# A change to a kernel

A Trainium2 kernel in raw Bass. Each change is traced through the code before it is run; then its result is given, and at the end why.

## The inputs

From the reference program:

~~~python
kernel_name = 'mk_macaron_d1_jaxref_r8_5de910'
_drawn_inputs = setup_inputs
def setup_inputs(seed: int=0):
    np.random.seed(seed)
    _w = jnp.asarray
    def _L0_attn_setup():
        import jax, jax.numpy as jnp
        import numpy as np
        BATCH, SEQ, D_MODEL, STATE_DIM = (8, 256, 128, 128)
        def _cayley_circulant_eigenvalues(a_params, n):
            half_n = n // 2
            a_full = jnp.zeros((n,), dtype=a_params.dtype)
            a_full = a_full.at[1:half_n].set(a_params[:half_n - 1])
            a_full = a_full.at[half_n + 1:].set(-a_params[:half_n - 1][::-1])
            omega = jnp.fft.fft(a_full).imag
            w2 = omega * omega
            denom = 1.0 + w2
            return ((1.0 - w2) / denom + 1j * (-2.0 * omega / denom)).astype(jnp.complex64)
        key = jax.random.key(seed)
        k1, k2, k3, k4 = jax.random.split(key, 4)
        u = jax.random.normal(k1, (BATCH, SEQ, D_MODEL), dtype=jnp.float32)
        a_params = jax.random.normal(k2, (STATE_DIM // 2,), dtype=jnp.float32) * 0.1
        B_w = jax.random.normal(k3, (STATE_DIM, D_MODEL), dtype=jnp.float32) / np.sqrt(D_MODEL).astype(np.float32)
        C_w = jax.random.normal(k4, (D_MODEL, STATE_DIM), dtype=jnp.float32) / np.sqrt(STATE_DIM).astype(np.float32)
        D = jnp.zeros((D_MODEL,), dtype=jnp.float32)
        return {'u': u, 'a_params': a_params, 'B_w': B_w, 'C_w': C_w, 'D': D}
    _L0_attn_in = _L0_attn_setup()
    def _L0_ffn_setup():
        import jax, jax.numpy as jnp
        import numpy as np
        B, S, D = (4, 256, 128)
        E = 8
        F = 512
        T = B * S
        CAP = 160
        key = jax.random.key(seed)
        k1, k2, k3, k4 = jax.random.split(key, 4)
        inputs = jax.random.normal(k1, (B, S, D), dtype=jnp.float32)
        gate_w = jax.random.normal(k2, (D, E), dtype=jnp.float32) / np.sqrt(D)
        w1 = jax.random.normal(k3, (E, D, F), dtype=jnp.float32) / np.sqrt(D)
        w2 = jax.random.normal(k4, (E, F, D), dtype=jnp.float32) / np.sqrt(F)
        return {'inputs': inputs, 'gate_w': gate_w, 'w1': w1, 'w2': w2}
    _L0_ffn_in = _L0_ffn_setup()
    _d = {'L0_attn_u': _L0_attn_in['u'], 'L0_attn_a_params': _L0_attn_in['a_params'], 'L0_attn_B_w': _L0_attn_in['B_w'], 'L0_attn_C_w': _L0_attn_in['C_w'], 'L0_attn_D': _L0_attn_in['D'], 'L0_ffn_gate_w': _L0_ffn_in['gate_w'], 'L0_ffn_w1': _L0_ffn_in['w1'], 'L0_ffn_w2': _L0_ffn_in['w2']}
    _x0 = _d['L0_attn_u']
    _d['L0_attn_u'] = jax.random.normal(jax.random.fold_in(jax.random.key(seed), 1), (8, 512, 128), dtype=_x0.dtype)
    del _x0
    return _d
def setup_inputs(seed=0):
    import zlib
    import numpy as np
    out = dict(_drawn_inputs(seed))
    spreads = {'L0_attn_D': (0.0, 0.8)}
    factors = {}
    for name, (base, spread) in spreads.items():
        noise = np.random.default_rng([zlib.crc32(name.encode()), seed]).standard_normal(out[name].shape)
        drawn = base * np.exp(spread * noise) if base else spread * noise
        out[name] = jnp.asarray(drawn.astype(out[name].dtype))
    for name, factor in factors.items():
        out[name] = (out[name] * factor).astype(out[name].dtype)
    return out
~~~

## The kernel

This version passes the check below. Parts that the changes do not touch are left out, as marked.

~~~python
import concourse.bass as bass
from concourse import mybir
from contextlib import ExitStack
def macaron_moe_ssm_kernel(nc, x_in, x_turned, a_params, b_w, c_w_turned, d_skip, gate_w, w1, w2, const_early, const_late, out):
    F32, F16, BF16, I32, U32 = (mybir.dt.float32, mybir.dt.float16, mybir.dt.bfloat16, mybir.dt.int32,
                                mybir.dt.uint32)
    ALU, ACT, AX = mybir.AluOpType, mybir.ActivationFunctionType, mybir.AxisListType.X
    NB, SEQ, D = x_in.shape
    E, _, F = w1.shape
    P = 128
    T = NB * SEQ
    TB = SEQ // P
    NT = T // P
    CAP = 160
    SLOTS = E * CAP
    NS = SLOTS // P
    FC = F // P
    HC = FC // 2
    Q = 32
    NQ = SLOTS // Q
    PIECES = [[(0, NB // 2), (NB // 2, NB)], [(0, 3), (3, 6), (6, NB)]]
    HALF = NT // 2
    SKIP = 2.0 * T
    EPS = 1e-5
    ctx = ExitStack()
    with ctx:
        def sb(name, shape, dt=F32):
            return ctx.enter_context(nc.sbuf_tensor(name, shape, dt))
        def sem(name):
            return ctx.enter_context(nc.semaphore(name))
        bank = [ctx.enter_context(nc.psum_tensor(f"bank{i}", [P, 512], F32)) for i in range(8)]
        ce = sb("ce", [P, const_early.shape[1]])
        cl = sb("cl", [P, const_late.shape[1]])
        at = [0]
        def part(n):
            at[0] += n
            return ce[:, at[0] - n:at[0]]
        ident, center, sines = part(P), part(P), part(P)
        tri_less_one, rev, iota_q, iota_nq, token1 = part(P), part(E), part(Q), part(NQ), part(NT)
        basis_in, basis_out, basis_turned = cl[:, 0:2 * P], cl[:, 2 * P:3 * P], cl[:, 3 * P:4 * P]
        tri_bf = sb("tri_bf", [P, P], BF16)
        ones_bf = sb("ones_bf", [P, P], BF16)
        restart = [[sb(f"restart{n}_{k}", [P, E, (b1 - b0) * TB], BF16) for k, (b0, b1) in enumerate(PIECES[n])]
                   for n in range(2)]
        eps = sb("eps", [P, 1])
        par = sb("par", [P // 2, 1])
# ... lines 47 to 49 left out
        gate = sb("gate", [P, E])
        gate_c = sb("gate_c", [P, Q])
        w1s = sb("w1s", [P, E, F])
        w2s = sb("w2s", [P, E, FC, D])
        xt = sb("xt", [P, T])
        x1 = sb("x1", [P, NT, D])
        x2 = sb("x2", [P, NT, D])
        xT = sb("xT", [P, 2, SEQ])
        lgT = sb("lgT", [P, 2, SEQ])
        top = sb("top", [P, NT])
        is_top = sb("is_top", [P, NT, E])
        key = sb("key", [P, NT, E])
        top_key = sb("top_key", [P, NT])
        chosen = [[sb(f"chosen{n}_{k}", [P, E, (b1 - b0) * TB], BF16) for k, (b0, b1) in enumerate(PIECES[n])]
                  for n in range(2)]
# ... lines 65 to 69 left out
        slot_f = sb("slot_f", [P, NT])
        slot_i = sb("slot_i", [P, NT], I32)
        split_i = sb("split_i", [P, 2, NT], I32)
        split_f = sb("split_f", [P, 2, NT])
        hot_place = sb("hot_place", [P, NT, Q], F16)
        hot_quad = sb("hot_quad", [P, NT, NQ], F16)
        hot_tok = sb("hot_tok", [P, NT, NQ], F16)
        found = sb("found", [Q, 2, NQ])
        unfilled = sb("unfilled", [Q, NQ])
        tok_lo = sb("tok_lo", [Q, NQ])
# ... lines 80 to 100 left out
        st = sb("st", [P, SEQ + 1])
# ... lines 102 to 120 left out
        x1_dram = nc.dram_tensor("x1_scratch", [T, D], F32, kind="Internal").ap()
        x_rows = x_in.rearrange("b s d -> (b s) d")
        out_rows = out.rearrange("b s d -> (b s) d")
        def tiles(rows, b):
            return rows[b * SEQ:(b + 1) * SEQ, :].rearrange("(c p) d -> p c d", p=P)
        d_early, d_late, d_gate, d_par, d_bw, d_cw, d_dsk = (sem(f"d_{n}") for n in
                                                             ("early", "late", "gate", "par", "bw", "cw", "dsk"))
        d_w1 = [sem(f"d_w1_{i}") for i in range(2)]
        d_w2 = [sem(f"d_w2_{i}") for i in range(2)]
        d_xt = [sem(f"d_xt{b}") for b in range(NB)]
        d_x1 = [sem(f"d_x1_{b}") for b in range(NB)]
# ... lines 132 to 135 left out
        pool_set, pool_chain, dve_chain = sem("pool_set"), sem("pool_chain"), sem("dve_chain")
        set_ps, set_sb = sem("set_ps"), sem("set_sb")
        gate_ps, gate_sb, omega_ps, tables = sem("gate_ps"), sem("gate_sb"), sem("omega_ps"), sem("tables")
        xT_ps, xT_sb, logits = sem("xT_ps"), sem("xT_sb"), sem("logits")
        lgT_ps, lgT_sb = sem("lgT_ps"), sem("lgT_sb")
        def piece(n, k):
            return n * len(PIECES[0]) + k
        marked, ranked, rank_read, hot, placed, indexed = (sem(n) for n in ("marked", "ranked", "rank_read", "hot",
                                                                            "placed", "indexed"))
# ... lines 145 to 150 left out
        def experts_before(j):
            return -(-(j + 1) * P // CAP)
        def tiles_before(e):
            return -(-(e + 1) * CAP // P)
        pe_steps = [(s[0], int(s[1])) for s in
                    "i0 i1 u0 i2 i3 u1 d0 l0 l1 l2 i4 i5 u2 l3 d1 i6 i7 u3 l4 l5 d2 i8 i9 u4 l6 l7 l8 l9 d3".split()]
        dve_steps = [(s[0], int(s[1])) for s in "i0 i1 i2 i3 i4 i5 i6 i7 d0 i8 i9 d1 l0 d2 d3".split()]
        pe_out = dve_out = 0
        for e in range(4, E + 1):
            if e < E:
# ... lines 161 to 174 left out
        def _(sp):
            for b in range(NB):
                sp.dma_start(xt[:, b * SEQ:(b + 1) * SEQ], x_turned[:, b * SEQ:(b + 1) * SEQ]).then_inc(d_xt[b], 16)
            for i in range(2):
                h = slice(i * E // 2, (i + 1) * E // 2)
                sp.dma_start(w1s[:, h, :], w1[h].rearrange("e d f -> d e f")).then_inc(d_w1[i], 16)
                for e in range(i * E // 2, (i + 1) * E // 2):
                    sp.dma_start(w2s[:, e, :, :], w2[e].rearrange("(c p) d -> p c d", p=P)).then_inc(d_w2[i], 16)
            sp.dma_start(x1_dram, x_rows).then_inc(d_fill, 16)
            sp.wait_ge(d_fill, 16)
            sp.wait_ge(d_scatter, 16 * NS)
            for b in range(NB):
                sp.dma_start(x1[:, b * TB:(b + 1) * TB, :], tiles(x1_dram, b)).then_inc(d_x1[b], 16)
            for b in range(NB):
                sp.wait_ge(x2_r, b + 1)
                sp.dma_start(tiles(out_rows, b), x2[:, b * TB:(b + 1) * TB, :]).then_inc(d_out, 16)
            sp.wait_ge(d_out, 16 * NB)
            sp.wait_ge(d_scatter, 16 * NS * 2)
        @block.gpsimd
        def _(pool):
            links = [0]
            def link(ins):
                links[0] += 1
                ins.then_inc(pool_chain, 1)
                pool.wait_ge(pool_chain, links[0])
            nc.gpsimd.memset(ones_bf[:, :], 1.0)
            nc.gpsimd.memset(eps[:, :], EPS)
            for n in range(2):
                for mask in restart[n]:
                    link(nc.gpsimd.memset(mask[:, :, :], 1.0))
                    nc.gpsimd.memset(mask[:, :, 0:1], 0.0)
            pool.wait_ge(d_early, 16)
            nc.gpsimd.tensor_copy(tri_bf[:, :], tri_less_one).then_inc(pool_set, 1)
            nc.gpsimd.memset(xg[:, :, :], 0.0).then_inc(pool_set, 1)
            def gather(n):
                pool.wait_ge(indexed, n + 1)
                pool.wait_ge(pool_set, 2)
                if n == 1:
                    pool.wait_ge(d_out, 16 * NB)
                    pool.wait_ge(row_sb, NS)
                for j in range(NS):
                    pool.indirect_dma_start(xg[:, j, :], None, (x_rows, out_rows)[n],
                                            bass.IndirectOffsetOnAxis(ap=tok[:, j:j + 1], axis=0),
                                            bounds_check=T - 1, oob_is_err=False).then_inc(d_gather[j], 16)
# ... lines 219 to 243 left out
            def turn_back(b):
                pool.wait_ge(vq_sb, b + 1)
                if b >= 1:
                    pool.wait_ge(z_r, b)
                nc.gpsimd.tensor_tensor(vb[:, :], vq[:, :], st[:, 0:SEQ], ALU.mult).then_inc(vb_r, 1)
# ... lines 249 to 264 left out
        @block.scalar
        def _(act):
            act.dma_start(gate[:, :], gate_w).then_inc(d_gate, 16)
            act.dma_start(ce[:, :], const_early).then_inc(d_early, 16)
            act.dma_start(par[:, :], a_params.rearrange("(n o) -> n o", o=1)).then_inc(d_par, 16)
            act.dma_start(bw[:, :], b_w).then_inc(d_bw, 16)
            act.dma_start(cwT[:, :], c_w_turned).then_inc(d_cw, 16)
            act.dma_start(dsk[:, :], d_skip.partition_broadcast(P)).then_inc(d_dsk, 16)
            act.dma_start(cl[:, :], const_late).then_inc(d_late, 16)
            act.wait_ge(pool_set, 1)
            nc.scalar.activation(gsd[:, 0:1], eps[:, 0:1], ACT.Sqrt)
            for k in range(len(PIECES[0])):
                act.wait_ge(lgT_ps, k + 1)
                nc.scalar.copy(lgT[:, k, :], bank[2 + k][:, :]).then_inc(lgT_sb, 1)
            act.wait_ge(set_ps, 1)
            nc.scalar.copy(g1[:, :], bank[4][:, 0:P])
            nc.scalar.copy(g2[:, :], bank[4][:, P:2 * P])
            nc.scalar.copy(bt[:, :], bank[6][:, 0:2 * P]).then_inc(tables, 1)
            def copy_xT(b):
                act.wait_ge(xT_ps, b + 1)
                if b >= 2:
                    act.wait_ge(logits, len(PIECES[0]) + b - 1)
                nc.scalar.copy(xT[:, b % 2, :], bank[1][:, :]).then_inc(xT_sb, 1)
            def slots(n):
                def slot_in(j):
                    act.wait_ge(slotT_ps, n * NS + j + 1)
                    nc.scalar.copy(xcT[:, j * P:(j + 1) * P],
                                   bank[j % 2][:, 0:P]).then_inc(slotT_sb, 1)
                def relu(e):
                    for half in range(2):
                        act.wait_ge(h_ps, n * 2 * E + 2 * e + half + 1)
                        if e >= 2:
                            act.wait_ge(eo_ps, n * E + e - 1)
                        nc.scalar.activation(hT[:, e % 2, half * HC:(half + 1) * HC, :],
                                             bank[4 + half][:, 0:HC * CAP]
                                             .rearrange("p (c s) -> p c s", c=HC), ACT.Relu).then_inc(h_sb, 1)
                for kind, i in pe_steps:
                    if kind == "i":
                        slot_in(i)
                        if i == NS - 1:
                            act.wait_ge(gvar, n + 1)
                            nc.scalar.activation(gsd[:, :], gmv[:, :, 1], ACT.Sqrt, bias=eps[:, 0:1]).then_inc(gsd_r, 1)
                    elif kind == "u":
                        relu(i)
                        if i == 4:
                            act.wait_ge(lg_r, n + 1)
                            nc.scalar.activation(pe_[:, :, :], lg[:, :, :], ACT.Exp).then_inc(pe_r, 1)
# ... lines 312 to 345 left out
        def _(dve):
            links = [0]
            def link(ins):
                links[0] += 1
                ins.then_inc(dve_chain, 1)
                dve.wait_ge(dve_chain, links[0])
            V = nc.vector
# ... lines 353 to 365 left out
            def powers(first, last):
                for level in range(first, last):
                    m = 1 << level
                    V.tensor_scalar(tmp[:, 0, 0:m], st[:, 1:m + 1], st[:, m:m + 1], None, ALU.mult)
                    link(V.tensor_scalar(tmp[:, 1, 0:m], ct[:, 1:m + 1], st[:, m:m + 1], None, ALU.mult))
                    V.scalar_tensor_tensor(ct[:, m + 1:2 * m + 1], ct[:, 1:m + 1], ct[:, m:m + 1], tmp[:, 0, 0:m],
                                           ALU.mult, ALU.subtract)
                    link(V.scalar_tensor_tensor(st[:, m + 1:2 * m + 1], st[:, 1:m + 1], ct[:, m:m + 1],
                                                tmp[:, 1, 0:m], ALU.mult, ALU.add))
            def mark(n, k):
                b0, b1 = PIECES[n][k]
                nb, wd = b1 - b0, (b1 - b0) * TB
                ts = slice(b0 * TB, b1 * TB)
                def by_batch(a):
                    return a.rearrange("p (b c) e -> p b c e", c=TB)
                def over_experts(a):
                    return by_batch(a.unsqueeze(2).broadcast_to([P, wd, E]))
                if n == 0:
                    lt = bank[2 + k % 2][:, 0:TB * nb * Q].rearrange("p (c b q) -> p b c q", b=nb, q=Q)[:, :, :, 0:E]
                    dve.wait_ge(logits, k + 1)
                else:
                    lt = by_batch(bank[2 + k % 2][:, 0:wd * E].rearrange("p (t e) -> p t e", e=E))
                    dve.wait_ge(logits, len(PIECES[0]) + b1)
                link(V.reduce_max(top[:, ts].rearrange("p (b c) -> p b c", c=TB), lt, axis=AX))
                link(V.tensor_tensor(by_batch(is_top[:, ts, :]), lt, over_experts(top[:, ts]), ALU.is_equal))
                link(V.tensor_tensor(key[:, ts, :], is_top[:, ts, :], rev.unsqueeze(1).broadcast_to([P, wd, E]), ALU.mult))
                link(V.reduce_max(top_key[:, ts], key[:, ts, :], axis=AX))
                link(V.tensor_tensor(chosen[n][k][:, :, :].rearrange("p e t -> p t e"), key[:, ts, :],
                                     top_key[:, ts].unsqueeze(2).broadcast_to([P, wd, E]), ALU.is_equal))
                V.tensor_tensor_scan(counted[n][k][:, :, :].rearrange("p e t -> p (e t)"),
                                     restart[n][k][:, :, :].rearrange("p e t -> p (e t)"),
                                     chosen[n][k][:, :, :].rearrange("p e t -> p (e t)"), 0.0,
                                     ALU.mult, ALU.add).then_inc(marked, 1)
            def make_hot(n, k):
# ... lines 400 to 410 left out
                V.tensor_scalar(split_i[:, 0, ts], slot_i[:, ts], Q - 1, None, ALU.bitwise_and)
                link(V.tensor_scalar(split_i[:, 1, ts], slot_i[:, ts], Q.bit_length() - 1, None, ALU.logical_shift_right))
                link(V.tensor_copy(split_f[:, :, ts], split_i[:, :, ts]))
                link(V.tensor_tensor(hot_quad[:, ts, :], split_f[:, 1, ts].unsqueeze(2).broadcast_to([P, wd, NQ]),
                                     iota_nq.unsqueeze(1).broadcast_to([P, wd, NQ]), ALU.is_equal))
                V.tensor_tensor(hot_place[:, ts, :], split_f[:, 0, ts].unsqueeze(2).broadcast_to([P, wd, Q]),
                                iota_q.unsqueeze(1).broadcast_to([P, wd, Q]), ALU.is_equal)
                V.tensor_tensor(hot_tok[:, ts, :], hot_quad[:, ts, :],
                                token1[:, ts].unsqueeze(2).broadcast_to([P, wd, NQ]), ALU.mult).then_inc(hot, 1)
            def index(n):
                dve.wait_ge(placed, n + 1)
                link(V.tensor_copy(found[:, :, :], bank[7][0:Q, 0:2 * NQ].rearrange("p (a t) -> p a t", a=2)))
                V.tensor_tensor(tok_lo[:, :], found[:, 0, :], found[:, 1, :], ALU.add)
# ... lines 424 to 432 left out
            def slots(n):
                def slot_in(j):
                    dve.wait_ge(d_gather[j], 16 * (n + 1))
                    link(V.bn_stats(gstat[:, j, :], xg[:, j, :]))
                    link(V.bn_aggr(gmv[:, j, :], gstat[:, j, :]))
                    ins = V.tensor_scalar(xc[:, j, :], xg[:, j, :], gmv[:, j, 0:1], None, ALU.subtract)
                    ins.then_inc(centered, 1)
                    if j == NS - 1:
                        V.memset(om[:, 0:1], 0.0).then_inc(gvar, 1)
                def half_prob():
                    dve.wait_ge(gsd_r, n + 1)
                    link(V.reciprocal(grs[:, :], gsd[:, :]))
                    dve.wait_ge(slot_logits, n + 1)
                    link(V.tensor_tensor(lg[:, :, :], bank[2][:, 0:NS * E].rearrange("p (t e) -> p t e", e=E),
                                         grs[:, :].unsqueeze(2).broadcast_to([P, NS, E]), ALU.mult))
                    link(V.reduce_max(lgx[:, :], lg[:, :, :], axis=AX))
                    V.tensor_tensor(lg[:, :, :], lg[:, :, :], lgx[:, :].unsqueeze(2).broadcast_to([P, NS, E]),
                                    ALU.subtract).then_inc(lg_r, 1)
                def half_prob_end():
                    dve.wait_ge(pe_r, n + 1)
                    link(V.reduce_sum(psm[:, :], pe_[:, :, :], axis=AX))
                    link(V.reciprocal(prc[:, :], psm[:, :]))
                    link(V.scalar_tensor_tensor(gscale[:, :], grs[:, :], 0.5, prc[:, :], ALU.mult, ALU.mult))
                ended = False
                for kind, i in dve_steps:
                    if kind == "i":
                        slot_in(i)
                    elif kind == "l":
                        half_prob()
                    elif kind == "d":
                        dve.wait_ge(eo_ps, n * E + i + 1)
                        V.tensor_copy(eoT[:, i * CAP:(i + 1) * CAP], bank[6 + i % 2][:, 0:CAP]).then_inc(eo_sb, 1)
                        if n == 0 and 5 <= i < 8:
                            powers(i + 1, i + 2)
                    else:
                        if not ended:
                            half_prob_end()
                            ended = True
                        dve.wait_ge(row_ps, n * NS + i + 1)
                        V.scalar_tensor_tensor(xnew[:, i, :], bank[2 + i % 2][:, 0:P],
                                               gscale[:, i:i + 1], xg[:, i, :], ALU.mult, ALU.add).then_inc(row_sb, 1)
            powers(0, 3)
            dve.wait_ge(pool_set, 1)
            for k in range(len(PIECES[0])):
                mark(0, k)
                make_hot(0, k)
# ... lines 479 to 533 left out
        @block.tensor
        def _(pe):
            M = nc.tensor.matmul
            pe.wait_ge(d_early, 16)
            pe.wait_ge(d_gate, 16)
            M(bank[5][:, 0:E], center, gate[:, :], start=True, stop=True).then_inc(gate_ps, 1)
            pe.wait_ge(d_par, 16)
            M(bank[7][:, 0:1], sines[0:P // 2, :], par[:, :], start=True, stop=True).then_inc(omega_ps, 1)
            def turn_x2(b):
                pe.wait_ge(x2_r, b + 1)
                if b >= 1:
                    pe.wait_ge(xT_sb, b)
                for c in range(TB):
                    ins = nc.tensor.transpose(bank[1][:, c * P:(c + 1) * P], x2[:, b * TB + c, :], ident)
                ins.then_inc(xT_ps, 1)
            def gate_turned(k):
                b0, b1 = PIECES[0][k]
                for b in range(b0, b1):
                    pe.wait_ge(d_xt[b], 16)
                    ins = M(bank[2 + k][(b - b0) * Q:(b - b0 + 1) * Q, :], gate_c[:, :], xt[:, b * SEQ:(b + 1) * SEQ],
                            start=True, stop=True)
                ins.then_inc(lgT_ps, 1)
            def turn_logits(k):
                pe.wait_ge(lgT_sb, k + 1)
                for c in range(TB):
                    ins = nc.tensor.transpose(bank[2 + k][:, c * P:(c + 1) * P], lgT[:, k, c * P:(c + 1) * P], ident)
                ins.then_inc(logits, 1)
            def gate_x2(b):
                k = [b0 <= b < b1 for b0, b1 in PIECES[1]].index(True)
                pe.wait_ge(xT_sb, b + 1)
                if k >= 2 and b == PIECES[1][k][0]:
                    pe.wait_ge(rank_read, piece(1, k - 2) + 1)
                for c in range(TB):
                    t = (b - PIECES[1][k][0]) * TB + c
                    ins = M(bank[2 + k % 2][:, t * E:(t + 1) * E], xT[:, b % 2, c * P:(c + 1) * P], gate_c[:, 0:E],
                            start=True, stop=True)
                ins.then_inc(logits, 1)
            def rank(n, k):
                wd = (PIECES[n][k][1] - PIECES[n][k][0]) * TB
                pe.wait_ge(marked, piece(n, k) + 1)
                q = bank[2 + k % 2][:, 0:wd * E].rearrange("p (e t) -> p e t", e=E)
                for before in range(k):
                    last = (PIECES[n][before][1] - PIECES[n][before][0]) * TB - 1
                    M(q, ones_bf[:, :], counted[n][before][:, :, last:last + 1].broadcast_to([P, E, wd]),
                      start=(before == 0), stop=False)
                M(q, ones_bf[:, :], counted[n][k][:, :, :], start=(k == 0), stop=False)
                M(q, tri_bf[:, :], chosen[n][k][:, :, :], start=False, stop=True).then_inc(ranked, 1)
            def place(n, k):
                pe.wait_ge(hot, piece(n, k) + 1)
                for t in range(PIECES[n][k][0] * TB, PIECES[n][k][1] * TB):
                    h = t // HALF
                    ins = M(bank[7][0:Q, h * NQ:(h + 1) * NQ], hot_place[:, t, :], hot_tok[:, t, :],
                            start=(t % HALF == 0), stop=(t % HALF == HALF - 1))
                if k == len(PIECES[n]) - 1:
                    ins.then_inc(placed, 1)
            def slots(n):
                for kind, i in pe_steps:
                    if kind == "i":
                        pe.wait_ge(centered, n * NS + i + 1)
                        if i >= 2:
                            pe.wait_ge(slotT_sb, n * NS + i - 1)
                        nc.tensor.transpose(bank[i % 2][:, 0:P], xc[:, i, :], ident)\
                            .then_inc(slotT_ps, 1)
                    elif kind == "l":
                        pe.wait_ge(slotT_sb, n * NS + i + 1)
                        pe.wait_ge(indexed, n + 1)
                        ins = M(bank[2][:, i * E:(i + 1) * E], xcT[:, i * P:(i + 1) * P], gate[:, :], start=True, stop=True)
                        if i == NS - 1:
                            ins.then_inc(slot_logits, 1)
                    elif kind == "u":
                        if n == 0 and i % (E // 2) == 0:
                            pe.wait_ge(d_w1[i // (E // 2)], 16)
                        pe.wait_ge(slotT_sb, n * NS + tiles_before(i))
                        for half in range(2):
                            if i >= 1:
                                pe.wait_ge(h_sb, n * 2 * E + 2 * (i - 1) + half + 1)
                            for c in range(HC):
                                ch = half * HC + c
                                ins = M(bank[4 + half][:, c * CAP:(c + 1) * CAP],
                                        w1s[:, i, ch * P:(ch + 1) * P], xcT[:, i * CAP:(i + 1) * CAP],
                                        start=True, stop=True)
                            ins.then_inc(h_ps, 1)
                    elif kind == "d":
                        if n == 0 and i % (E // 2) == 0:
                            pe.wait_ge(d_w2[i // (E // 2)], 16 * (E // 2))
                        pe.wait_ge(h_sb, n * 2 * E + 2 * i + 2)
                        if i >= 2:
                            pe.wait_ge(eo_sb, n * E + i - 1)
                        for c in range(FC):
                            ins = M(bank[6 + i % 2][:, 0:CAP], w2s[:, i, c, :], hT[:, i % 2, c, :],
                                    start=(c == 0), stop=(c == FC - 1))
                        ins.then_inc(eo_ps, 1)
                    else:
                        pe.wait_ge(eo_sb, n * E + min(E, experts_before(i)))
                        if i == 0:
                            pe.wait_ge(lg_r, n + 1)
                        if i >= 2:
                            pe.wait_ge(row_sb, n * NS + i - 1)
                        nc.tensor.transpose(bank[2 + i % 2][:, 0:P], eoT[:, i * P:(i + 1) * P], ident)\
                            .then_inc(row_ps, 1)
            pe.wait_ge(gate_sb, 1)
            gate_turned(0)
            gate_turned(1)
            turn_logits(0)
            turn_logits(1)
            pe.wait_ge(pool_set, 1)
            rank(0, 0)
            pe.wait_ge(d_late, 16)
            pe.wait_ge(d_bw, 16)
            pe.wait_ge(d_cw, 16)
            M(bank[6][:, 0:2 * P], bw[:, :], basis_in, start=True, stop=True)
            M(bank[4][:, 0:P], basis_out, cwT[:, :], start=True, stop=True)
            M(bank[4][:, P:2 * P], basis_turned, cwT[:, :], start=True, stop=True).then_inc(set_ps, 1)
            place(0, 0)
            rank(0, 1)
            place(0, 1)
            pe.wait_ge(tables, 1)
            slots(0)
            def turn_u(b):
                pe.wait_ge(u_r, b + 1)
                if b >= 1:
                    pe.wait_ge(uT_sb, b)
                for c in range(TB):
                    ins = nc.tensor.transpose(bank[0][:, c * P:(c + 1) * P], u[:, b % 2, c, :], ident)
                ins.then_inc(uT_ps, 1)
            def read_out(b):
                pe.wait_ge(zc_r, b + 1)
                pe.wait_ge(zs_r, b + 1)
                if b >= 1:
                    pe.wait_ge(x2_r, b)
                for c in range(TB):
                    cs = slice(c * P, (c + 1) * P)
                    M(bank[6][:, cs], zc[:, b % 2, cs], g1[:, :], start=True, stop=False)
                    ins = M(bank[6][:, cs], zs[:, b % 2, cs], g2[:, :], start=False, stop=True)
                ins.then_inc(y_ps, 1)
            pe.wait_ge(row_sb, NS)
            turn_u(0)
            for i in range(NB + 2):
                if i < NB:
                    pe.wait_ge(uT_sb, i + 1)
                    if i >= 1:
                        pe.wait_ge(va_r, i)
                        pe.wait_ge(vq_sb, i)
                    M(bank[4][:, :], bt[:, 0:P], uT[:, i % 2, :], start=True, stop=True)
                    M(bank[5][:, :], bt[:, P:2 * P], uT[:, i % 2, :], start=True, stop=True).then_inc(v_ps, 1)
                if 0 <= i - 1 < NB:
                    read_out(i - 1)
                if i + 1 < NB:
                    turn_u(i + 1)
                for k, (_, b1) in enumerate(PIECES[1][:-1]):
                    if i == b1 + 2:
                        rank(1, k)
                    if i == b1 + 3:
                        place(1, k)
                if 0 <= i - 2 < NB:
                    gate_x2(i - 2)
                if 0 <= i - 1 < NB:
                    turn_x2(i - 1)
            rank(1, len(PIECES[1]) - 1)
            place(1, len(PIECES[1]) - 1)
            slots(1)
def shape_constants(np, P, E, NQ, NT):
    n = np.arange(P)
    eye = np.eye(P)
    k = np.arange(P) % (P // 2)
    rows = np.arange(1, P + 1)
    sines = -2.0 * np.sin(2 * np.pi * ((rows[:, None] * k[None, :]) % P) / P)
    sines[P // 2 - 1:, :] = 0.0
    early = np.concatenate([
        eye, eye - 1.0 / P, sines,
        (n[:, None] <= n[None, :]).astype(float) - 1.0,
        np.tile(E - np.arange(E), (P, 1)), np.tile(np.arange(32), (P, 1)), np.tile(np.arange(NQ), (P, 1)), (np.arange(NT)[None, :] % (NT // 2)) * P + n[:, None] + 1.0], axis=1)
    q = np.arange(P // 2)
    cos = np.cos(2 * np.pi * ((n[:, None] * q[None, :]) % P) / P)
    sin = np.sin(2 * np.pi * ((n[:, None] * q[None, :]) % P) / P)
    alt = (-1.0) ** n
    re_in, im_in = cos, -sin
    im_in[:, 0] = alt
    re_out, im_out = 2.0 / P * cos, -2.0 / P * sin
    re_out[:, 0], im_out[:, 0] = 1.0 / P, alt / P
    late = np.concatenate([re_in, im_in, im_in, -re_in, re_out, im_out, im_out, -re_out], axis=1)
    return early.astype(np.float32), late.astype(np.float32)
def kernel(**inputs):
    import numpy as np
    import concourse.bacc as bacc
    from concourse.bass_utils import run_bass_kernel_spmd
    ins = {n: np.ascontiguousarray(inputs[n]) for n in (
        "L0_attn_u", "L0_attn_a_params", "L0_attn_B_w", "L0_attn_C_w", "L0_attn_D", "L0_ffn_gate_w", "L0_ffn_w1", "L0_ffn_w2")}
    x = ins["L0_attn_u"]
    shape, n_experts = x.shape, ins["L0_ffn_w1"].shape[0]
    early, late = shape_constants(np, 128, n_experts, n_experts * 160 // 32, shape[0] * shape[1] // 128)
    arrays = {
        "x": x, "x_turned": np.ascontiguousarray(x.reshape(-1, shape[2]).T), "a_params": ins["L0_attn_a_params"],
        "b_w": ins["L0_attn_B_w"], "c_w_turned": np.ascontiguousarray(ins["L0_attn_C_w"].T), "d_skip": ins["L0_attn_D"],
        "gate_w": ins["L0_ffn_gate_w"], "w1": ins["L0_ffn_w1"], "w2": ins["L0_ffn_w2"],
        "const_early": early, "const_late": late}
    nc = bacc.Bacc("TRN2", target_bir_lowering=False, num_devices=1)
    args = [nc.dram_tensor(n, a.shape, mybir.dt.from_np(a.dtype), kind="ExternalInput").ap()
            for n, a in arrays.items()]
    out = nc.dram_tensor("out", shape, mybir.dt.float32, kind="ExternalOutput").ap()
    macaron_moe_ssm_kernel(nc, *args, out)
    r = run_bass_kernel_spmd(nc, [arrays], core_ids=[0])
    return r.results[0]["out"]
~~~

## The check

Each version is built for the chip and then run in the instruction-level simulator with its race detector on. The run must end, and the outputs must be finite and agree with the reference within bounds. A version can fail by a data race, a semaphore race, a deadlock, NaN or inf, wrong values, a read of memory that it has not written, or a refusal by the build. The simulator fills memory that was never written with NaN and refuses most reads of bytes that still belong to an earlier tile.

## Change 1, to the kernel above

~~~diff
--- before.py
+++ after.py
@@ -1,7 +1,7 @@
 import concourse.bass as bass
 from concourse import mybir
 from contextlib import ExitStack
-def macaron_moe_ssm_kernel(nc, x_in, x_turned, a_params, b_w, c_w_turned, d_skip, gate_w, w1, w2, const_early, const_late, out):
+def macaron_moe_ssm_kernel(nc, x_in, x_turned, a_params, b_w, c_w_turned, d_skip, gate_w, w1, w2, const_center, const_early, const_late, out):
     F32, F16, BF16, I32, U32 = (mybir.dt.float32, mybir.dt.float16, mybir.dt.bfloat16, mybir.dt.int32,
                                 mybir.dt.uint32)
     ALU, ACT, AX = mybir.AluOpType, mybir.ActivationFunctionType, mybir.AxisListType.X
@@ -18,8 +18,9 @@
     HC = FC // 2
     Q = 32
     NQ = SLOTS // Q
-    PIECES = [[(0, NB // 2), (NB // 2, NB)], [(0, 3), (3, 6), (6, NB)]]
+    PIECES = [[(0, NB)], [(0, 3), (3, 6), (6, NB)]]
     HALF = NT // 2
+    WARM_SLOTS, WARM_SSM = 9, 8
     SKIP = 2.0 * T
     EPS = 1e-5
     ctx = ExitStack()
@@ -29,16 +30,22 @@
         def sem(name):
             return ctx.enter_context(nc.semaphore(name))
         bank = [ctx.enter_context(nc.psum_tensor(f"bank{i}", [P, 512], F32)) for i in range(8)]
+        center = sb("center", [P, P])
         ce = sb("ce", [P, const_early.shape[1]])
         cl = sb("cl", [P, const_late.shape[1]])
         at = [0]
         def part(n):
             at[0] += n
             return ce[:, at[0] - n:at[0]]
-        ident, center, sines = part(P), part(P), part(P)
+        ident, sines = part(P), part(P)
         tri_less_one, rev, iota_q, iota_nq, token1 = part(P), part(E), part(Q), part(NQ), part(NT)
         basis_in, basis_out, basis_turned = cl[:, 0:2 * P], cl[:, 2 * P:3 * P], cl[:, 3 * P:4 * P]
         tri_bf = sb("tri_bf", [P, P], BF16)
+        rev_bf = sb("rev_bf", [P, E], BF16)
+        token1_half = sb("token1_half", [P, NT], F16)
+        quad_no = sb("quad_no", [P, NQ, NT], F16)
+        place_no = sb("place_no", [P, Q, NT], F16)
+        warm_in = sb("warm_in", [P, SEQ], BF16)
         ones_bf = sb("ones_bf", [P, P], BF16)
         restart = [[sb(f"restart{n}_{k}", [P, E, (b1 - b0) * TB], BF16) for k, (b0, b1) in enumerate(PIECES[n])]
                    for n in range(2)]
@@ -57,8 +64,8 @@
         xT = sb("xT", [P, 2, SEQ])
         lgT = sb("lgT", [P, 2, SEQ])
         top = sb("top", [P, NT])
-        is_top = sb("is_top", [P, NT, E])
-        key = sb("key", [P, NT, E])
+        is_top = sb("is_top", [P, NT, E], BF16)
+        key = sb("key", [P, NT, E], BF16)
         top_key = sb("top_key", [P, NT])
         chosen = [[sb(f"chosen{n}_{k}", [P, E, (b1 - b0) * TB], BF16) for k, (b0, b1) in enumerate(PIECES[n])]
                   for n in range(2)]
@@ -70,10 +77,10 @@
         slot_f = sb("slot_f", [P, NT])
         slot_i = sb("slot_i", [P, NT], I32)
         split_i = sb("split_i", [P, 2, NT], I32)
-        split_f = sb("split_f", [P, 2, NT])
-        hot_place = sb("hot_place", [P, NT, Q], F16)
-        hot_quad = sb("hot_quad", [P, NT, NQ], F16)
-        hot_tok = sb("hot_tok", [P, NT, NQ], F16)
+        split_f = sb("split_f", [P, 2, NT], F16)
+        hot_place = sb("hot_place", [P, Q, NT], F16)
+        hot_quad = sb("hot_quad", [P, NQ, NT], F16)
+        hot_tok = sb("hot_tok", [P, NQ, NT], F16)
         found = sb("found", [Q, 2, NQ])
         unfilled = sb("unfilled", [Q, NQ])
         tok_lo = sb("tok_lo", [Q, NQ])
@@ -123,6 +130,7 @@
         out_rows = out.rearrange("b s d -> (b s) d")
         def tiles(rows, b):
             return rows[b * SEQ:(b + 1) * SEQ, :].rearrange("(c p) d -> p c d", p=P)
+        eps_set, d_center = sem("eps_set"), sem("d_center")
         d_early, d_late, d_gate, d_par, d_bw, d_cw, d_dsk = (sem(f"d_{n}") for n in
                                                              ("early", "late", "gate", "par", "bw", "cw", "dsk"))
         d_w1 = [sem(f"d_w1_{i}") for i in range(2)]
@@ -153,8 +161,8 @@
         def tiles_before(e):
             return -(-(e + 1) * CAP // P)
         pe_steps = [(s[0], int(s[1])) for s in
-                    "i0 i1 u0 i2 i3 u1 d0 l0 l1 l2 i4 i5 u2 l3 d1 i6 i7 u3 l4 l5 d2 i8 i9 u4 l6 l7 l8 l9 d3".split()]
-        dve_steps = [(s[0], int(s[1])) for s in "i0 i1 i2 i3 i4 i5 i6 i7 d0 i8 i9 d1 l0 d2 d3".split()]
+                    "i0 i1 u0 i2 u1 d0 i3 i4 l0 l1 l2 u2 i5 i6 d1 u3 l3 l4 i7 i8 d2 l5 l6 i9 u4 l7 l8 l9 d3".split()]
+        dve_steps = [(s[0], int(s[1])) for s in "i0 i1 i2 i3 i4 i5 i6 d0 i7 i8 d1 i9 l0 d2 d3".split()]
         pe_out = dve_out = 0
         for e in range(4, E + 1):
             if e < E:
@@ -197,18 +205,23 @@
                 links[0] += 1
                 ins.then_inc(pool_chain, 1)
                 pool.wait_ge(pool_chain, links[0])
+            nc.gpsimd.memset(eps[:, :], EPS).then_inc(eps_set, 1)
             nc.gpsimd.memset(ones_bf[:, :], 1.0)
-            nc.gpsimd.memset(eps[:, :], EPS)
+            nc.gpsimd.memset(warm_in[:, :], 1.0)
             for n in range(2):
                 for mask in restart[n]:
                     link(nc.gpsimd.memset(mask[:, :, :], 1.0))
                     nc.gpsimd.memset(mask[:, :, 0:1], 0.0)
             pool.wait_ge(d_early, 16)
+            nc.gpsimd.tensor_copy(rev_bf[:, :], rev)
             nc.gpsimd.tensor_copy(tri_bf[:, :], tri_less_one).then_inc(pool_set, 1)
+            nc.gpsimd.tensor_copy(quad_no[:, :, :], iota_nq.unsqueeze(2).broadcast_to([P, NQ, NT]))
+            nc.gpsimd.tensor_copy(place_no[:, :, :], iota_q.unsqueeze(2).broadcast_to([P, Q, NT]))
+            nc.gpsimd.tensor_copy(token1_half[:, :], token1).then_inc(pool_set, 1)
             nc.gpsimd.memset(xg[:, :, :], 0.0).then_inc(pool_set, 1)
             def gather(n):
                 pool.wait_ge(indexed, n + 1)
-                pool.wait_ge(pool_set, 2)
+                pool.wait_ge(pool_set, 3)
                 if n == 1:
                     pool.wait_ge(d_out, 16 * NB)
                     pool.wait_ge(row_sb, NS)
@@ -265,15 +278,16 @@
         @block.scalar
         def _(act):
             act.dma_start(gate[:, :], gate_w).then_inc(d_gate, 16)
+            act.dma_start(center[:, :], const_center).then_inc(d_center, 16)
             act.dma_start(ce[:, :], const_early).then_inc(d_early, 16)
             act.dma_start(par[:, :], a_params.rearrange("(n o) -> n o", o=1)).then_inc(d_par, 16)
             act.dma_start(bw[:, :], b_w).then_inc(d_bw, 16)
             act.dma_start(cwT[:, :], c_w_turned).then_inc(d_cw, 16)
             act.dma_start(dsk[:, :], d_skip.partition_broadcast(P)).then_inc(d_dsk, 16)
             act.dma_start(cl[:, :], const_late).then_inc(d_late, 16)
-            act.wait_ge(pool_set, 1)
+            act.wait_ge(eps_set, 1)
             nc.scalar.activation(gsd[:, 0:1], eps[:, 0:1], ACT.Sqrt)
-            for k in range(len(PIECES[0])):
+            for k in range(2):
                 act.wait_ge(lgT_ps, k + 1)
                 nc.scalar.copy(lgT[:, k, :], bank[2 + k][:, :]).then_inc(lgT_sb, 1)
             act.wait_ge(set_ps, 1)
@@ -283,7 +297,7 @@
             def copy_xT(b):
                 act.wait_ge(xT_ps, b + 1)
                 if b >= 2:
-                    act.wait_ge(logits, len(PIECES[0]) + b - 1)
+                    act.wait_ge(logits, 2 + b - 1)
                 nc.scalar.copy(xT[:, b % 2, :], bank[1][:, :]).then_inc(xT_sb, 1)
             def slots(n):
                 def slot_in(j):
@@ -374,21 +388,30 @@
                                                 tmp[:, 1, 0:m], ALU.mult, ALU.add))
             def mark(n, k):
                 b0, b1 = PIECES[n][k]
-                nb, wd = b1 - b0, (b1 - b0) * TB
+                wd = (b1 - b0) * TB
                 ts = slice(b0 * TB, b1 * TB)
                 def by_batch(a):
                     return a.rearrange("p (b c) e -> p b c e", c=TB)
-                def over_experts(a):
-                    return by_batch(a.unsqueeze(2).broadcast_to([P, wd, E]))
                 if n == 0:
-                    lt = bank[2 + k % 2][:, 0:TB * nb * Q].rearrange("p (c b q) -> p b c q", b=nb, q=Q)[:, :, :, 0:E]
-                    dve.wait_ge(logits, k + 1)
+                    half = NB // 2
+                    groups = [(j * half * TB, bank[2 + j][:, 0:TB * half * Q]
+                               .rearrange("p (c b q) -> p b c q", b=half, q=Q)[:, :, :, 0:E]) for j in range(2)]
+                    dve.wait_ge(logits, 2)
                 else:
-                    lt = by_batch(bank[2 + k % 2][:, 0:wd * E].rearrange("p (t e) -> p t e", e=E))
-                    dve.wait_ge(logits, len(PIECES[0]) + b1)
-                link(V.reduce_max(top[:, ts].rearrange("p (b c) -> p b c", c=TB), lt, axis=AX))
-                link(V.tensor_tensor(by_batch(is_top[:, ts, :]), lt, over_experts(top[:, ts]), ALU.is_equal))
-                link(V.tensor_tensor(key[:, ts, :], is_top[:, ts, :], rev.unsqueeze(1).broadcast_to([P, wd, E]), ALU.mult))
+                    groups = [(b0 * TB, by_batch(bank[2 + k % 2][:, 0:wd * E].rearrange("p (t e) -> p t e", e=E)))]
+                    dve.wait_ge(logits, 2 + b1)
+                for t0, lt in groups:
+                    g = slice(t0, t0 + lt.shape[1] * TB)
+                    ins = V.reduce_max(top[:, g].rearrange("p (b c) -> p b c", c=TB), lt, axis=AX)
+                link(ins)
+                for t0, lt in groups:
+                    gw = lt.shape[1] * TB
+                    g = slice(t0, t0 + gw)
+                    ins = V.tensor_tensor(by_batch(is_top[:, g, :]), lt,
+                                          by_batch(top[:, g].unsqueeze(2).broadcast_to([P, gw, E])), ALU.is_equal)
+                link(ins)
+                link(V.tensor_tensor(key[:, ts, :], is_top[:, ts, :],
+                                     rev_bf[:, :].unsqueeze(1).broadcast_to([P, wd, E]), ALU.mult))
                 link(V.reduce_max(top_key[:, ts], key[:, ts, :], axis=AX))
                 link(V.tensor_tensor(chosen[n][k][:, :, :].rearrange("p e t -> p t e"), key[:, ts, :],
                                      top_key[:, ts].unsqueeze(2).broadcast_to([P, wd, E]), ALU.is_equal))
@@ -411,12 +434,12 @@
                 V.tensor_scalar(split_i[:, 0, ts], slot_i[:, ts], Q - 1, None, ALU.bitwise_and)
                 link(V.tensor_scalar(split_i[:, 1, ts], slot_i[:, ts], Q.bit_length() - 1, None, ALU.logical_shift_right))
                 link(V.tensor_copy(split_f[:, :, ts], split_i[:, :, ts]))
-                link(V.tensor_tensor(hot_quad[:, ts, :], split_f[:, 1, ts].unsqueeze(2).broadcast_to([P, wd, NQ]),
-                                     iota_nq.unsqueeze(1).broadcast_to([P, wd, NQ]), ALU.is_equal))
-                V.tensor_tensor(hot_place[:, ts, :], split_f[:, 0, ts].unsqueeze(2).broadcast_to([P, wd, Q]),
-                                iota_q.unsqueeze(1).broadcast_to([P, wd, Q]), ALU.is_equal)
-                V.tensor_tensor(hot_tok[:, ts, :], hot_quad[:, ts, :],
-                                token1[:, ts].unsqueeze(2).broadcast_to([P, wd, NQ]), ALU.mult).then_inc(hot, 1)
+                link(V.tensor_tensor(hot_quad[:, :, ts], split_f[:, 1, ts].unsqueeze(1).broadcast_to([P, NQ, wd]),
+                                     quad_no[:, :, ts], ALU.is_equal))
+                V.tensor_tensor(hot_place[:, :, ts], split_f[:, 0, ts].unsqueeze(1).broadcast_to([P, Q, wd]),
+                                place_no[:, :, ts], ALU.is_equal)
+                V.tensor_tensor(hot_tok[:, :, ts], hot_quad[:, :, ts],
+                                token1_half[:, ts].unsqueeze(1).broadcast_to([P, NQ, wd]), ALU.mult).then_inc(hot, 1)
             def index(n):
                 dve.wait_ge(placed, n + 1)
                 link(V.tensor_copy(found[:, :, :], bank[7][0:Q, 0:2 * NQ].rearrange("p (a t) -> p a t", a=2)))
@@ -457,13 +480,15 @@
                 for kind, i in dve_steps:
                     if kind == "i":
                         slot_in(i)
+                        if n == 0 and i == 9:
+                            powers(6, 7)
                     elif kind == "l":
                         half_prob()
                     elif kind == "d":
                         dve.wait_ge(eo_ps, n * E + i + 1)
                         V.tensor_copy(eoT[:, i * CAP:(i + 1) * CAP], bank[6 + i % 2][:, 0:CAP]).then_inc(eo_sb, 1)
-                        if n == 0 and 5 <= i < 8:
-                            powers(i + 1, i + 2)
+                        if n == 0 and i in (1, 3):
+                            powers(7 + i // 2, 8 + i // 2)
                     else:
                         if not ended:
                             half_prob_end()
@@ -472,7 +497,7 @@
                         V.scalar_tensor_tensor(xnew[:, i, :], bank[2 + i % 2][:, 0:P],
                                                gscale[:, i:i + 1], xg[:, i, :], ALU.mult, ALU.add).then_inc(row_sb, 1)
             powers(0, 3)
-            dve.wait_ge(pool_set, 1)
+            dve.wait_ge(pool_set, 2)
             for k in range(len(PIECES[0])):
                 mark(0, k)
                 make_hot(0, k)
@@ -534,11 +559,17 @@
         @block.tensor
         def _(pe):
             M = nc.tensor.matmul
-            pe.wait_ge(d_early, 16)
+            pe.wait_ge(d_center, 16)
             pe.wait_ge(d_gate, 16)
-            M(bank[5][:, 0:E], center, gate[:, :], start=True, stop=True).then_inc(gate_ps, 1)
-            pe.wait_ge(d_par, 16)
-            M(bank[7][:, 0:1], sines[0:P // 2, :], par[:, :], start=True, stop=True).then_inc(omega_ps, 1)
+            M(bank[5][:, 0:E], center[:, :], gate[:, :], start=True, stop=True).then_inc(gate_ps, 1)
+            pe.wait_ge(gate_sb, 1)
+            def keep_warm(n):
+                for _ in range(n):
+                    M(bank[4][:, :], ones_bf[:, :], warm_in[:, :], start=True, stop=True)
+            def omega():
+                pe.wait_ge(d_early, 16)
+                pe.wait_ge(d_par, 16)
+                M(bank[7][:, 0:1], sines[0:P // 2, :], par[:, :], start=True, stop=True).then_inc(omega_ps, 1)
             def turn_x2(b):
                 pe.wait_ge(x2_r, b + 1)
                 if b >= 1:
@@ -547,10 +578,10 @@
                     ins = nc.tensor.transpose(bank[1][:, c * P:(c + 1) * P], x2[:, b * TB + c, :], ident)
                 ins.then_inc(xT_ps, 1)
             def gate_turned(k):
-                b0, b1 = PIECES[0][k]
-                for b in range(b0, b1):
+                for b in range(k * NB // 2, (k + 1) * NB // 2):
                     pe.wait_ge(d_xt[b], 16)
-                    ins = M(bank[2 + k][(b - b0) * Q:(b - b0 + 1) * Q, :], gate_c[:, :], xt[:, b * SEQ:(b + 1) * SEQ],
+                    j = b - k * NB // 2
+                    ins = M(bank[2 + k][j * Q:(j + 1) * Q, :], gate_c[:, :], xt[:, b * SEQ:(b + 1) * SEQ],
                             start=True, stop=True)
                 ins.then_inc(lgT_ps, 1)
             def turn_logits(k):
@@ -582,7 +613,7 @@
                 pe.wait_ge(hot, piece(n, k) + 1)
                 for t in range(PIECES[n][k][0] * TB, PIECES[n][k][1] * TB):
                     h = t // HALF
-                    ins = M(bank[7][0:Q, h * NQ:(h + 1) * NQ], hot_place[:, t, :], hot_tok[:, t, :],
+                    ins = M(bank[7][0:Q, h * NQ:(h + 1) * NQ], hot_place[:, :, t], hot_tok[:, :, t],
                             start=(t % HALF == 0), stop=(t % HALF == HALF - 1))
                 if k == len(PIECES[n]) - 1:
                     ins.then_inc(placed, 1)
@@ -631,23 +662,23 @@
                             pe.wait_ge(row_sb, n * NS + i - 1)
                         nc.tensor.transpose(bank[2 + i % 2][:, 0:P], eoT[:, i * P:(i + 1) * P], ident)\
                             .then_inc(row_ps, 1)
-            pe.wait_ge(gate_sb, 1)
             gate_turned(0)
+            omega()
             gate_turned(1)
             turn_logits(0)
             turn_logits(1)
-            pe.wait_ge(pool_set, 1)
-            rank(0, 0)
             pe.wait_ge(d_late, 16)
             pe.wait_ge(d_bw, 16)
             pe.wait_ge(d_cw, 16)
             M(bank[6][:, 0:2 * P], bw[:, :], basis_in, start=True, stop=True)
             M(bank[4][:, 0:P], basis_out, cwT[:, :], start=True, stop=True)
             M(bank[4][:, P:2 * P], basis_turned, cwT[:, :], start=True, stop=True).then_inc(set_ps, 1)
+            pe.wait_ge(pool_set, 1)
+            rank(0, 0)
             place(0, 0)
-            rank(0, 1)
-            place(0, 1)
             pe.wait_ge(tables, 1)
+            pe.wait_ge(indexed, 1)
+            keep_warm(WARM_SLOTS)
             slots(0)
             def turn_u(b):
                 pe.wait_ge(u_r, b + 1)
@@ -667,6 +698,8 @@
                     ins = M(bank[6][:, cs], zs[:, b % 2, cs], g2[:, :], start=False, stop=True)
                 ins.then_inc(y_ps, 1)
             pe.wait_ge(row_sb, NS)
+            pe.wait_ge(d_x1[0], 16)
+            keep_warm(WARM_SSM)
             turn_u(0)
             for i in range(NB + 2):
                 if i < NB:
@@ -676,6 +709,8 @@
                         pe.wait_ge(vq_sb, i)
                     M(bank[4][:, :], bt[:, 0:P], uT[:, i % 2, :], start=True, stop=True)
                     M(bank[5][:, :], bt[:, P:2 * P], uT[:, i % 2, :], start=True, stop=True).then_inc(v_ps, 1)
+                if i - 2 == NB - 2:
+                    gate_x2(i - 2)
                 if 0 <= i - 1 < NB:
                     read_out(i - 1)
                 if i + 1 < NB:
@@ -683,14 +718,19 @@
                 for k, (_, b1) in enumerate(PIECES[1][:-1]):
                     if i == b1 + 2:
                         rank(1, k)
-                    if i == b1 + 3:
+                    if i == b1 + 3 and b1 + 3 <= NB:
                         place(1, k)
-                if 0 <= i - 2 < NB:
+                if 0 <= i - 2 < NB - 2 or i - 2 == NB - 1:
                     gate_x2(i - 2)
                 if 0 <= i - 1 < NB:
                     turn_x2(i - 1)
+            for k, (_, b1) in enumerate(PIECES[1][:-1]):
+                if b1 + 3 > NB:
+                    place(1, k)
             rank(1, len(PIECES[1]) - 1)
             place(1, len(PIECES[1]) - 1)
+            pe.wait_ge(indexed, 2)
+            keep_warm(WARM_SLOTS)
             slots(1)
 def shape_constants(np, P, E, NQ, NT):
     n = np.arange(P)
@@ -700,7 +740,7 @@
     sines = -2.0 * np.sin(2 * np.pi * ((rows[:, None] * k[None, :]) % P) / P)
     sines[P // 2 - 1:, :] = 0.0
     early = np.concatenate([
-        eye, eye - 1.0 / P, sines,
+        eye, sines,
         (n[:, None] <= n[None, :]).astype(float) - 1.0,
         np.tile(E - np.arange(E), (P, 1)), np.tile(np.arange(32), (P, 1)), np.tile(np.arange(NQ), (P, 1)), (np.arange(NT)[None, :] % (NT // 2)) * P + n[:, None] + 1.0], axis=1)
     q = np.arange(P // 2)
@@ -712,7 +752,7 @@
     re_out, im_out = 2.0 / P * cos, -2.0 / P * sin
     re_out[:, 0], im_out[:, 0] = 1.0 / P, alt / P
     late = np.concatenate([re_in, im_in, im_in, -re_in, re_out, im_out, im_out, -re_out], axis=1)
-    return early.astype(np.float32), late.astype(np.float32)
+    return (eye - 1.0 / P).astype(np.float32), early.astype(np.float32), late.astype(np.float32)
 def kernel(**inputs):
     import numpy as np
     import concourse.bacc as bacc
@@ -721,12 +761,12 @@
         "L0_attn_u", "L0_attn_a_params", "L0_attn_B_w", "L0_attn_C_w", "L0_attn_D", "L0_ffn_gate_w", "L0_ffn_w1", "L0_ffn_w2")}
     x = ins["L0_attn_u"]
     shape, n_experts = x.shape, ins["L0_ffn_w1"].shape[0]
-    early, late = shape_constants(np, 128, n_experts, n_experts * 160 // 32, shape[0] * shape[1] // 128)
+    center, early, late = shape_constants(np, 128, n_experts, n_experts * 160 // 32, shape[0] * shape[1] // 128)
     arrays = {
         "x": x, "x_turned": np.ascontiguousarray(x.reshape(-1, shape[2]).T), "a_params": ins["L0_attn_a_params"],
         "b_w": ins["L0_attn_B_w"], "c_w_turned": np.ascontiguousarray(ins["L0_attn_C_w"].T), "d_skip": ins["L0_attn_D"],
         "gate_w": ins["L0_ffn_gate_w"], "w1": ins["L0_ffn_w1"], "w2": ins["L0_ffn_w2"],
-        "const_early": early, "const_late": late}
+        "const_center": center, "const_early": early, "const_late": late}
     nc = bacc.Bacc("TRN2", target_bir_lowering=False, num_devices=1)
     args = [nc.dram_tensor(n, a.shape, mybir.dt.from_np(a.dtype), kind="ExternalInput").ap()
             for n, a in arrays.items()]
~~~

### Trace

1. The diff, hunk by hunk.
   - Signature and host: `const_center` becomes its own input. `early` loses that block, and `part` offsets follow.
   - `PIECES[0]` becomes one piece; `WARM_*` constants are added.
   - New buffers: `center`, `rev_bf`, `token1_half`, `quad_no`, `place_no`, `warm_in`. `is_top` and `key` become BF16, `split_f` becomes F16, and the `hot_*` buffers turn to [P, Q or NQ, NT].
   - New semaphores: `eps_set`, `d_center`.
   - `pe_steps` and `dve_steps` are reordered.
   - Pool: earlier `eps`, more copies; `pool_set` now reaches 3.
   - ACT: waits on `eps_set`; uses literal 2 for the logits counts.
   - DVE: `mark` by groups, `make_hot` layouts, `powers` moved to `i9`, `d1` and `d3`.
   - PE: `omega` moved, `keep_warm` on bank 4, `gate_x2(6)` earlier, `place(1,1)` later.

2. Constants. `early` is now eye, sines, tri and the rest, and the parts are `ident, sines`, then `tri_less_one...`: aligned. `center[:, :]` is loaded by ACT under `d_center`, which PE waits for before the gate matmul. `ident` is first read in `turn_logits`, after `omega()` has waited `d_early`. Closed.

3. Could moving `omega()` behind `pe.wait_ge(gate_sb, 1)` lock PE and DVE? It would only if DVE waited for `omega_ps` before it raised `gate_sb`. Those DVE lines are left out and unchanged, so the order is not decided by the printed lines.

4. `pool_set`: `tri_bf` gives 1, `token1_half` 2, `xg` 3. DVE waits 2 before `mark`, by which time `rev_bf`, `quad_no`, `place_no` and the restart masks precede it on Pool, each core working in its own partitions. `gather` waits 3. PE waits 1 before it reads `tri_bf`, and `ones_bf` and `warm_in` come earlier on Pool. ACT reads `eps` after `eps_set`. No read is left ahead of its writer.

5. Precision. `key` holds 0 to 8, exact in BF16. `token1` reaches 15*128+127+1 = 2048, exact in F16. The low part of a slot is below 32, and a skip slot near 8192 shifted by 5 gives about 256, also exact. `top_key` stays F32.

6. `mark(0,0)`: groups start at t0 = 0 and 16, banks 2 and 3, gw = 4*4 = 16. `logits >= 2` covers both transposes. Linking only the second instruction of each pair rests on one DVE queue, which the Trainium skill's PSUM page calls strict FIFO; the wait follows the later one. `rank(0,0)` writes bank 2 columns 0:256 only after `marked`. Fits.

7. Counts with one piece: `piece(1,k)` = 1+k. `logits` ends at 2+8. `copy_xT(2)` waits 3, met by `gate_x2(0)`; `copy_xT(7)` waits 8, met by `gate_x2(5)` at i = 7. `mark(1,k)` waits 2+b1 = 5, 8, 10. All are reached.

8. The PE tail. `gate_x2(6)` at i = 8 waits `xT_sb` 7 (turned at i = 7) and `rank_read` 2. `place(1,0)` at i = 6 already waited for `hot` 2, so `make_hot(1,0)` has begun to deliver. `place(1,1)` after the loop waits `hot` 3, whose rank was at i = 8. `gate_x2(7)` runs at i = 9. The halves in bank 7 still accumulate in tile order 0..31, one group after the other, so no `first_mm` clears an open sum.

9. `keep_warm` writes bank 4. The first call follows `tables`, after ACT's `g1` and `g2` copies. The second follows `row_sb` 10, behind every relu through the `h_sb` waits in `d`. The third follows `indexed` 2, behind `x2_r` of the last batch. Its operands are BF16 [P,P] and [P,512], one bank of output. Legal.

10. `pe_steps`. `u1` needs tiles_before = 3 and `i2` precedes it; `u4` needs 7 and `i9` precedes it. `relu(2)` needs `eo_ps` 1 and `d0` precedes `u2`; `relu(3)` needs 2 and `d1` precedes `u3`; `relu(4)` needs 3 and `d2` precedes `u4`. `d2` needs `eo_sb` 1, and `d3` needs 2.

11. Against `dve_steps` = `i0 i1 i2 i3 i4 i5 i6 d0 i7 i8 d1 i9 l0 d2 d3`: PE `i7` needs `centered` 8, given after DVE `d0`, whose `eo_ps` 1 comes from PE before `i3`. PE `i9` needs `centered` 10, after DVE `d1`, whose `eo_ps` 2 comes before PE `i7`. DVE `l0` needs PE `l9`, which nothing later than DVE `d1` feeds. ACT waits `lg_r` after `relu(4)`, and PE reaches `l9` without `relu(4)`. No cycle.

12. `powers` under this order. The old lines ran levels 6, 7, 8 at d5, d6, d7, ascending. The new lines are `if n == 0 and i == 9: powers(6, 7)` inside the `i` branch, and `if n == 0 and i in (1, 3): powers(7 + i // 2, 8 + i // 2)` inside `d`. For i = 1 that is `powers(7, 8)`; for i = 3 it is `powers(8, 9)`. Which comes first, `d1` or `i9`? The string has `... i7 i8 d1 i9 l0 ...`, so the executed order is level 7, then level 6, then level 8.

13. What does level 7 read? m = 128: `st[:, 1:129]`, `st[:, 128:129]`, `ct[:, 1:129]`, `ct[:, 128:129]`. Who writes columns 65..128? Level 6, m = 64, writes `ct[:, m + 1:2 * m + 1]` = 65..128 and the same in `st`. That level now runs after `i9`. `powers(0, 3)` fills up to column 8; levels 3 to 5 must lie in left-out, unchanged lines, and fill up to column 64. The old schedule ran level 6 itself at d5, so no earlier complete pass is expected.

14. Follow it. At DVE `d1` the scalar `st[:, 128:129]` and half of the stream are memory no printed line has written, which the simulator holds as NaN. `tmp[:, 0, 0:128]` becomes NaN in all 128 columns, since the scalar multiplies every column. Then `ct[:, 129:257]` and `st[:, 129:257]` become NaN. Level 6 later fills 65..128 correctly but never repairs 129..256. Level 8 (m = 256) takes `st[:, 256:257]` as scalar and spreads NaN to 257..512. `turn_back` multiplies `vq` by `st[:, 0:SEQ]`, so the SSM output is poisoned.

15. Does anything shield it? A left-out memset of `st` and `ct` would leave finite but wrong powers instead; no printed line shows one. No semaphore can reorder the queue, since both levels stand in one DVE instruction stream.

16. Weighing: step 3 is open but hangs on unseen lines. Steps 12 to 14 are certain on every schedule: level 7 of the doubling runs before level 6. The forecast is NaN arising in `tmp`, `ct` and `st` and then in the outputs; the nearest alternatives are a report of the unwritten read itself, or wrong values if the tables were prefilled.

Verdict before the run: it produces NaN or inf (chance of passing: 4 in 100).

### Result

The version read memory that it had not written, or went out of bounds.

~~~text
RuntimeError: Attempt to read data for sbuf tensor st (id: 80) accessed memory that's partially uninitialized
~~~

## Trying a fix

Steps 12 to 14 found this. The message names `st`: level 7 at `d1` streams `st[:, 1:129]`, of which columns 65 to 128 await level 6 at `i9`, hence "partially uninitialized". The unwritten read is reported before any NaN reaches the outputs.

~~~diff
--- before.py
+++ after.py
@@ -482,5 +482,5 @@
                         slot_in(i)
                         if n == 0 and i == 9:
-                            powers(6, 7)
+                            powers(7, 8)
                     elif kind == "l":
                         half_prob()
@@ -489,5 +489,5 @@
                         V.tensor_copy(eoT[:, i * CAP:(i + 1) * CAP], bank[6 + i % 2][:, 0:CAP]).then_inc(eo_sb, 1)
                         if n == 0 and i in (1, 3):
-                            powers(7 + i // 2, 8 + i // 2)
+                            powers(5 + i, 6 + i)
                     else:
                         if not ended:
~~~

The step string stays as it is; `d1` now runs level 6, `i9` level 7 and `d3` level 8, so each doubling reads only columns that an earlier level filled. The number of links is unchanged. Level 6 at `d1` still needs levels 3 to 5, which likely stand ahead of `slots(0)` in lines not shown. The main risk is a second fault further on, in the reordered state-space tail, which the first run may not have reached. Chance of passing: 85 in 100.

The patched version passed the check.

The run confirms the ascending order 6, 7, 8 and shows no second fault in the state-space tail; the patched version was not run on a chip. The patch cures the fault with no added wait and keeps the three steps, moving level 6 to `d1` and level 7 to `i9`. Another place is `dve_steps`, with `i9` put before `d1` and the calls of change 1 kept; that was not run. That levels 3 to 5 come earlier rested on lines left out; the passing run bears it out, since the check fails a read of unwritten memory.

## Why change 1 failed

The rule, from `powers`: with m = 1 << level, a level reads columns 1 to m, of which columns 2 to m must already have been written by the levels below. Before the change, the calls at `d5`, `d6` and `d7` ran the levels in ascending order.

By the code a chip would be harmed too (not run): level 7 would multiply whatever lay in columns 65 to 128, and columns 129 to 256 would never be recomputed.

The trace in hindsight. The cause was reached, but step 16 put "NaN arising in `tmp`, `ct` and `st`" first; the run stopped at the unwritten read, which it named only as a nearest alternative. Steps 12 and 13 decided it, and they hold. The NaN spread in step 14 was not run.

Step 11 is false at "nothing later than DVE `d1` feeds": PE `l9` needs `slotT_sb` 10, hence `centered` 10 from DVE `i9`, which follows `d1`. There is still no cycle, because `i9` precedes `l0`.

The result settles step 15's doubt: no left-out line had prefilled all that level 7 reads of `st`. Step 3, resting on left-out lines, is settled by the patched version, which keeps `omega()` behind `pe.wait_ge(gate_sb, 1)` and passed: there is no lock there.

To carry over. When calls that double a table are moved onto different steps of a schedule list, write out the executed order from the list itself and check that each level's source columns were written before it runs.
